# A change to a kernel

A Trainium2 kernel in Tile for eight cores. Each change is traced through the code before it is run; then its result is given, and at the end why.

## The inputs

From the reference program:

~~~python
kernel_name = 'mk_sandwich_d1_jaxref_r4_b7be8c'
~~~

The reference program's inputs, by name, type and shape, before any split over the cores:

~~~text
L0_attn_x: bfloat16 [2, 4096, 256]
L0_attn_W_in: bfloat16 [1024, 256]
L0_attn_W_x: bfloat16 [34, 512]
L0_attn_W_dt: bfloat16 [512, 1]
L0_attn_b_dt: bfloat16 [512]
L0_attn_A_log: bfloat16 [512, 16]
L0_attn_B_bias: bfloat16 [16]
L0_attn_C_bias: bfloat16 [16]
L0_attn_B_norm_w: bfloat16 [16]
L0_attn_C_norm_w: bfloat16 [16]
L0_attn_rope_freqs: bfloat16 [8]
L0_attn_D: bfloat16 [512]
L0_attn_W_out: bfloat16 [256, 512]
L0_ffn_ln1_g: bfloat16 [256]
L0_ffn_ln1_b: bfloat16 [256]
L0_ffn_w1: bfloat16 [1024, 256]
L0_ffn_b1: bfloat16 [1024]
L0_ffn_ln2_g: bfloat16 [1024]
L0_ffn_ln2_b: bfloat16 [1024]
L0_ffn_w2: bfloat16 [256, 1024]
L0_ffn_b2: bfloat16 [256]
~~~

## The kernel

This version passes the check below. Parts that the changes do not touch are left out, as marked.

~~~python
import contextlib
import numpy as np
import concourse.bass as bass
from concourse import mybir
A = mybir.AluOpType
F = mybir.ActivationFunctionType
bf = mybir.dt.bfloat16
f32 = mybir.dt.float32
i32 = mybir.dt.int32
X = mybir.AxisListType.X
ENG = mybir.EngineType
NT = 9
NC = 1088
NP = 1090
SBS = [(0, 6), (6, 9)]
HALO = [48, 24, 24, 24] + [12] * 12
DECAY = 16.7
PIECES = [(64, 576), (576, 1088), (0, 64)]
def col(t):
    return 0 if t == 0 else 64 + 128 * (t - 1)
def input_shard_spec():
    return {}
def kernel(tc, ins, outs):
    nc = tc.nc
    V, S, G, T = nc.vector, nc.scalar, nc.gpsimd, nc.tensor
# ... lines 26 to 28 left out
    for r in range(8):
        tab[r, :, 0] = 1.0 if r % 4 == 0 else 0.0
        tab[r, :, 1] = 1.0 - tab[r, :, 0]
        for q in range(8):
            tab[r, :, 2 + q] = 1.0 if q // 4 == r // 4 and q < r else 0.0
    ftab = nc.inline_tensor(tab, name="ftab")
    pid = nc.sync.partition_id()
    es = contextlib.ExitStack()
    P = es.enter_context(tc.sbuf_pool(name="P", bufs=1))
    DR = es.enter_context(tc.tile_pool(name="DR", bufs=1, space=bass.MemoryType.DRAM))
    QF = es.enter_context(tc.sbuf_pool(name="QF", bufs=1))
    fs = contextlib.ExitStack()
    FP = fs.enter_context(tc.sbuf_pool(name="FP", bufs=1))
    F2 = fs.enter_context(tc.sbuf_pool(name="F2", bufs=3))
    PF = fs.enter_context(tc.psum_pool(name="PF", bufs=7))
    PW = fs.enter_context(tc.psum_pool(name="PW", bufs=1))
    def mm():
        return PF.tile([128, 512], f32, name="mm", tag="mm")
    def mmb():
        return PF.tile([128, 1024], bf, name="mmb", tag="mm")
    xt = P.tile([128, NT, 256], bf, name="xt")
# ... lines 50 to 54 left out
    fl = P.tile([128, 10], f32, name="fl")
    nc.sync.dma_start(out=fl[:], in_=ftab[bass.ds(pid, 1), :, :].rearrange("o p f -> (o p) f"))
    def vec(name, n, pool=P, eng=nc.sync):
        t = pool.tile([128, n], bf, name="v_" + name)
        eng.dma_start(out=t[:], in_=ins[name][:].rearrange("(c p) -> p c", p=128))
        return t
    def bc(name, o, eng=nc.sync):
        a = ins[name][:]
        eng.dma_start(out=o, in_=a.unsqueeze(0).to_broadcast([128, a.shape[0]]))
    Alog = FP.tile([128, 4, 16], bf, name="Alog")
    nc.scalar.dma_start(out=Alog[:], in_=ins["L0_attn_A_log"][:, :].rearrange("(c p) s -> p c s", p=128))
    WinT = FP.tile([128, 2, 1024], bf, name="WinT")
    nc.scalar.dma_start_transpose(WinT[:], ins["L0_attn_W_in"][:, :])
    w1T = FP.tile([128, 2, 1024], bf, name="w1T")
    w2T = FP.tile([128, 8, 256], bf, name="w2T")
    WoT = P.tile([128, 4, 256], bf, name="WoT")
# ... lines 71 to 73 left out
    wxn = FP.tile([34, 512], bf, name="wxn")
    nc.gpsimd.dma_start(out=wxn[:], in_=ins["L0_attn_W_x"][:, :])
    wdt = FP.tile([128, 4], bf, name="wdt")
# ... lines 77 to 83 left out
    bias32 = FP.tile([128, 32], bf, name="bias32")
    nw32 = FP.tile([128, 32], bf, name="nw32")
# ... lines 86 to 89 left out
    frq = FP.tile([128, 8], bf, name="frq")
    bc("L0_attn_rope_freqs", frq[:])
    Dd = vec("L0_attn_D", 4, FP)
    b2b = FP.tile([128, 256], bf, name="b2b")
    bc("L0_ffn_b2", b2b[:])
    ident = P.tile([128, 128], bf, name="ident")
    onesb = P.tile([128, 128], bf, name="onesb")
    V.memset(onesb[:], 1.0)
    G.affine_select(out=ident[:], in_=onesb[:], pattern=[[1, 128]], compare_op=A.is_equal, fill=0.0, base=0, channel_multiplier=-1)
    mhalf = P.tile([128, 32], f32, name="mhalf")
    V.memset(mhalf[:], -0.5)
    phalf = P.tile([128, 32], f32, name="phalf")
    V.memset(phalf[:], 0.5)
    onesf = P.tile([128, 128], f32, name="onesf")
    V.memset(onesf[:], 1.0)
    o512f = FP.tile([128, 128], f32, name="o512f")
    V.memset(o512f[:], 1.0 / 512)
    tri = FP.tile([128, 128], f32, name="tri")
    G.affine_select(out=tri[:], in_=onesf[:], pattern=[[1, 128]], compare_op=A.is_ge, fill=0.0, base=0, channel_multiplier=-1)
    ntop = FP.tile([128, 128], f32, name="ntop")
    V.memset(ntop[:], 0.0)
    V.memset(ntop[0:64, :], -1.0)
    o512 = FP.tile([128, 1], bf, name="o512")
    V.memset(o512[:], 1.0 / 512)
    xz = FP.tile([128, 256], bf, name="xz")
    V.memset(xz[:], 0.0)
    o1024 = P.tile([128, 128], bf, name="o1024")
    V.memset(o1024[:], 1.0 / 1024)
    xp = P.tile([128, 4, NP], bf, name="xp")
    sz = P.tile([128, 4, NP], bf, name="sz")
    dt16 = P.tile([128, 4, NP], bf, name="dt16")
    at = ax = QF.tile([128, 4, NP], bf, name="at", tag="qa")
    rr = QF.tile([128, 4, NP], bf, name="rr", tag="qb")
    rx = QF.tile([128, 4, NP], bf, name="rx", tag="qc")
    G.memset(dt16[:, :, NC:NP], 0.0)
    G.memset(rr[:, :, NC:NP], 0.0)
    mx = FP.tile([128, NT + 1], f32, name="mx")
    V.memset(mx[:, 0:1], 0.0)
    hl = P.tile([128, 64], f32, name="hl")
    V.memset(hl[:], 0.0)
    WxT = FP.tile([128, 4, 34], bf, name="WxT")
    WxB = FP.tile([128, 4, 2, 128], bf, name="WxB")
    wdtf = FP.tile([128, 4], f32, name="wdtf")
    bdtf = FP.tile([128, 4], f32, name="bdtf")
    def rpow(o, i, n, scale, eps, half, pool):
        t = pool.tile([128, 32], f32, name="rpt")
        V.tensor_scalar(t[:, 0:n], i, scale, eps, A.mult, A.add)
        G.tensor_tensor(o, t[:, 0:n], half[:, 0:n], A.pow)
    ms_ = tc.manual_schedule(engines={ENG.Activation, ENG.PE, ENG.Pool})
# ... lines 139 to 141 left out
    warm = PW.tile([128, 512], f32, name="warm", tag="mw")
    for _ in range(22):
        T.matmul(warm[:, 0:256], o1024[:], xz[:], start=True, stop=True)
    Ac = P.tile([128, 64], f32, name="Ac")
    S.activation(Ac[:], Alog[:].rearrange("p c s -> p (c s)"), F.Exp)
    epst = FP.tile([128, 1], f32, name="epst")
    V.memset(epst[:], 1e-5)
    S.preload_act_table(F.Sqrt)
    st = FP.tile([128, NT, 6], f32, name="st")
    mv = FP.tile([128, NT, 2], f32, name="mv")
    sd = FP.tile([128, NT], f32, name="sd")
    rs = FP.tile([128, NT], f32, name="rs")
    xnT = FP.tile([128, 2, NP], bf, name="xnT")
    V.memset(mv[:, 0, :], 1.0)
    def ln_stats(g_):
        for j in g_:
            q = 64 if j == 0 else 128
            V.bn_stats(st[0:q, j, :], xt[0:q, j, :])
            if j != g_[0]:
                i = g_[g_.index(j) - 1]
                q = 64 if i == 0 else 128
                V.bn_aggr(mv[0:q, i, :], st[0:q, i, :])
        q = 64 if g_[-1] == 0 else 128
        V.bn_aggr(mv[0:q, g_[-1], :], st[0:q, g_[-1], :])
    def ln_apply(js):
        p = mmb()
        o = 0
        for j in js:
            q = 64 if j == 0 else 128
            xn = F2.tile([128, 256], bf, name="xn")
            V.tensor_scalar(xn[0:q, :], xt[0:q, j, :], mv[0:q, j, 0:1], rs[0:q, j:j + 1], A.subtract, A.mult)
            for k in range(2):
                T.transpose(p[:, k * 512 + o:k * 512 + o + q], xn[0:q, k * 128:(k + 1) * 128], ident[0:q, 0:q])
            o += q
        pv = p[:].rearrange("p (k c) -> p k c", k=2)[:, :, 0:o]
        S.activation(xnT[:, :, col(js[0]):col(js[0]) + o], pv, F.Identity)
# ... lines 178 to 192 left out
    def proj1(e, a, b):
        p = mm()
        for k in range(2):
            T.matmul(p[:, 0:b - a], WinT[:, k, e * 128:(e + 1) * 128], xnT[:, k, a:b], start=k == 0, stop=k == 1)
        return p
    def psilu(ps_, dst, a, b, es_=range(4)):
        if b - a == 64:
            S.activation(dst[:, :, a:b], ps_[0][:, 0:256].rearrange("p (e n) -> p e n", e=4), F.Silu)
            return
        for e in es_:
            S.activation(dst[:, e, a:b], ps_[e][:, 0:b - a], F.Silu)
    def heat(n):
        w = mm()
        for _ in range(n):
            T.matmul(w[:, 0:256], o1024[:], xz[:], start=True, stop=True)
    absw = FP.tile([128, 4], f32, name="absw")
    def abs_sum(w, o):
        for i in range(2):
            V.tensor_reduce(absw[:, o + i:o + i + 1], w[:, i * 1024:(i + 1) * 1024], axis=X, op=A.add, apply_absolute_value=True)
# ... lines 212 to 241 left out
    W1g = P.tile([128, 2, 1024], bf, name="W1g")
    W2c = P.tile([128, 8, 257], bf, name="W2c")
    b1p = P.tile([128, 8], f32, name="b1p")
    cbc = P.tile([128, 256], f32, name="cbc")
    m1s = P.tile([128, 2], f32, name="m1s")
    t1 = FP.tile([128, 2, 1024], bf, name="t1")
    t2 = P.tile([128, 8, 256], bf, name="t2")
    w2x = FP.tile([128, 8, 256], bf, name="w2x")
    thr = FP.tile([128, 4], f32, name="thr")
    diagD = P.tile([128, 4, 128], bf, name="diagD")
    def pw():
        return PW.tile([128, 512], f32, name="mw", tag="mw")
    def flat(t):
        return t[:].rearrange("p a b -> p (a b)")
    def tern(src, tmp, tn, idx, eng=V):
        eng.tensor_scalar(tmp, src, thr[:, 2 + idx:3 + idx], None, A.is_lt)
        eng.tensor_scalar(tn, src, thr[:, idx:idx + 1], None, A.is_gt)
        eng.tensor_tensor(tn, tn, tmp, A.subtract)
    be2b = FP.tile([128, 8, 128], bf, name="be2b")
    g2f = P.tile([128, 8], f32, name="g2f")
    Ddf = P.tile([128, 4], f32, name="Ddf")
    g1f = FP.tile([128, 2], f32, name="g1f")
    G.tensor_copy(be2b[:], be2[:].unsqueeze(2).to_broadcast([128, 8, 128]))
    psilu(proj(0, *PIECES[2]), xp, *PIECES[2])
    th = FP.tile([128, NC], f32, name="th")
    lam = P.tile([128, NC], bf, name="lam")
    acc = FP.tile([128, 8], f32, name="acc")
    frqf = FP.tile([128, 8], f32, name="frqf")
    RT = P.tile([128, NT, 34], bf, name="RT")
    bn = FP.tile([128, NT, 32], f32, name="bn")
    sq = FP.tile([128, NT, 32], f32, name="sq")
    ms = FP.tile([128, 2 * NT], f32, name="ms")
    r2 = FP.tile([128, 2 * NT], f32, name="r2")
    lb = lam[:].unsqueeze(1)
    def products(a, b, la, lz, eng):
        eng.tensor_tensor(at[:, :, a:b], dt16[:, :, a:b], lb[:, :, a:b].to_broadcast([128, 4, b - a]), A.mult)
        eng.tensor_tensor(rr[:, :, a:b], dt16[:, :, a:b], at[:, :, a:b], A.subtract)
    def products2(a, b, la, lz, eng):
        eng.tensor_tensor(rx[:, :, la:lz], rr[:, :, la + 1:lz + 1], xp[:, :, la:lz], A.mult)
        eng.tensor_tensor(ax[:, :, a:b], at[:, :, a:b], xp[:, :, a:b], A.mult)
    def gates(k, a, b):
        pl = mm()
        for c in range(4):
            T.matmul(pl[:, 0:b - a], WxB[:, c, 1, :], xp[:, c, a:b], start=c == 0, stop=c == 3)
        S.activation(th[:, a:b], pl[:, 0:b - a], F.Tanh, scale=0.5)
        pd = mm()
        for c in range(4):
            T.matmul(pd[:, 0:b - a], WxB[:, c, 0, :], xp[:, c, a:b], start=c == 0, stop=c == 3)
        return pd
# ... lines 291 to 301 left out
    rm1 = FP.tile([128, 1], f32, name="rm1")
# ... lines 303 to 329 left out
    accr = FP.tile([128, 1], f32, name="accr")
    V.tensor_reduce(accr[:], acc[:], axis=X, op=A.add)
    ptot = PW.tile([128, 512], f32, name="mw", tag="mw")
# ... lines 333 to 337 left out
    win = FP.tile([128, 3, 4], f32, name="win")
    wa = FP.tile([128, 4, 16], f32, name="wa")
    worst = FP.tile([128, 1], f32, name="worst")
    isbad = FP.tile([128, 1], f32, name="isbad")
    badi = P.tile([1, 1], i32, name="badi")
    Av = Ac[:].rearrange("p (c s) -> p c s", s=16)
    for i, (h, s0, s1) in enumerate(((48, 0, 1), (24, 1, 4), (12, 4, 16))):
# ... lines 345 to 348 left out
    tot = P.tile([128, 1], f32, name="tot")
    V.tensor_copy(tot[:], ptot[:, 0:1])
    tots = P.tile([128, 8, 1], f32, name="tots")
# ... lines 352 to 359 left out
    md = FP.tile([128, NT], f32, name="md")
# ... lines 361 to 364 left out
    pc = PW.tile([128, 512], f32, name="mw", tag="mw")
# ... lines 366 to 375 left out
    MG = float(1.5 * 2 ** 23)
    dg = P.tile([128, NT, 17, 128], bf, name="dg")
    def exact_state():
        FB = ff.enter_context(tc.sbuf_pool(name="FB", bufs=1))
        G_ = FB.tile([128, 64], f32, name="fG")
        cum0 = FB.tile([128, 1], f32, name="fcum")
        first = FB.tile([128, 1], f32, name="ffirst")
# ... lines 383 to 386 left out
        with tc.For_i(0, (me % 4) * 16, 1) as i:
            B1 = 65
            xb = FB.tile([128, 256], bf, name="fx")
            nc.sync.dma_start(out=xb[0:B1, :], in_=x[bass.ds(nc.s_assert_within((me - me % 4) * 1024 + i * 64, 0, 7104), B1), :])
            fst = FB.tile([128, 6], f32, name="fst")
            fmv = FB.tile([128, 2], f32, name="fmv")
            fr = FB.tile([128, 1], f32, name="fr")
# ... lines 394 to 397 left out
            fxn = FB.tile([128, 256], bf, name="fxn")
# ... lines 399 to 402 left out
            fxT = FB.tile([128, 2, 128], bf, name="fxT")
# ... lines 404 to 408 left out
            fxp = FB.tile([128, 4, 128], bf, name="fxp")
# ... lines 410 to 414 left out
            fla = FB.tile([128, 128], f32, name="fla")
# ... lines 416 to 419 left out
            fdt = FB.tile([128, 4, 128], bf, name="fdt")
            for c in range(4):
                S.activation(fdt[:, c, 0:B1], p[:, 0:B1], F.Softplus, scale=wdtf[:, c:c + 1], bias=bdtf[:, c:c + 1])
            fat = FB.tile([128, 4, 128], bf, name="fat")
            frr = FB.tile([128, 4, 128], bf, name="frr")
# ... lines 425 to 427 left out
            frx = FB.tile([128, 4, 64], bf, name="frx")
# ... lines 429 to 433 left out
            fwT = FB.tile([64, 512], bf, name="fwT")
# ... lines 435 to 440 left out
            fmd = FB.tile([64, 1], f32, name="fmd")
            V.tensor_copy(fmd[:], p[0:64, 16:17])
            fb = FB.tile([64, 16], f32, name="fb")
# ... lines 444 to 447 left out
            fcu = FB.tile([64, 1], f32, name="fcu")
            V.tensor_tensor(fcu[:], p[0:64, 0:1], cum0[0:64, :], A.add)
            V.tensor_tensor(cum0[:], cum0[:], p[:, 1:2], A.add)
            fsq = FB.tile([64, 16], f32, name="fsq")
            fms = FB.tile([64, 1], f32, name="fms")
# ... lines 453 to 457 left out
            fan = FB.tile([64, 2, 8], f32, name="fan")
            fkk = FB.tile([64, 2, 8], f32, name="fkk")
            fsc = FB.tile([64, 2, 8], f32, name="fsc")
# ... lines 461 to 463 left out
            V.tensor_tensor(fan[:], fan[:], fkk[:], A.subtract)
            S.activation(fsc[:], fan[:], F.Sin, scale=float(2 * np.pi * (1 - 2e-7)))
            fq = [FB.tile([64, 8], f32, name=f"fq{t}") for t in range(4)]
            f2 = fb[:].rearrange("p (s t) -> p s t", t=2)
            V.tensor_tensor(fq[0][:], f2[:, :, 0], fsc[:, 1], A.mult)
            V.tensor_tensor(fq[1][:], f2[:, :, 1], fsc[:, 0], A.mult)
            V.tensor_tensor(fq[2][:], f2[:, :, 0], fsc[:, 0], A.mult)
            V.tensor_tensor(fq[3][:], f2[:, :, 1], fsc[:, 1], A.mult)
            fR = FB.tile([64, 16], bf, name="fR")
            fo = fR[:].rearrange("p (s t) -> p s t", t=2)
            V.tensor_tensor(fo[:, :, 0], fq[0][:], fq[1][:], A.subtract)
            V.tensor_tensor(fo[:, :, 1], fq[2][:], fq[3][:], A.add)
            fdg = FB.tile([64, 16, 64], bf, name="fdg")
            G.affine_select(out=fdg[:], in_=fR[:].unsqueeze(2).to_broadcast([64, 16, 64]), pattern=[[0, 16], [1, 64]], compare_op=A.is_equal, fill=0.0, base=0, channel_multiplier=-1)
            for c in range(4):
                fg = FB.tile([128, 16, 64], bf, name="fg")
                for h in range(2):
                    p = mm()
                    for s in range(8):
                        k = c * 16 + h * 8 + s
                        T.matmul(p[:, s * 64:(s + 1) * 64], fwT[:, c * 128:(c + 1) * 128], fdg[:, h * 8 + s, :], start=True, stop=True)
                        fE = FB.tile([128, 64], f32, name="fE")
                        S.activation(fE[:], fdt[:, c, 0:64], F.Exp, scale=Ac[:, k:k + 1])
                        V.tensor_tensor_scan(fg[:, h * 8 + s, :], fE[:], p[:, s * 64:(s + 1) * 64], G_[:, k:k + 1], A.mult, A.add)
                V.tensor_copy(G_[:, c * 16:(c + 1) * 16], fg[:, :, 63])
# ... lines 489 to 492 left out
    with tc.If(bad != 0):
        with contextlib.ExitStack() as ff:
            exact_state()
    G.tensor_scalar(W1g[:, 0, :], t1[:, 0, :], g1f[:, 0:1], None, A.mult)
    pmk = FP.tile([128, 8], f32, name="pmk")
    V.tensor_tensor(pmk[:], fl[:, 2:10], tots[:].rearrange("p r o -> p (r o)"), A.mult)
    off = FP.tile([128, 1], f32, name="off")
    V.tensor_reduce(off[:], pmk[:], axis=X, op=A.add)
    ang = FP.tile([128, 2, NT, 8], f32, name="ang")
    kk = FP.tile([128, 2, NT, 8], f32, name="kk")
    V.scalar_tensor_tensor(ang[:, 0], pc[:, 0:NT].unsqueeze(2).to_broadcast([128, NT, 8]), off[:], frqf[:].unsqueeze(1).to_broadcast([128, NT, 8]), A.add, A.mult)
    V.tensor_scalar(ang[:, 1], ang[:, 0], 0.25, None, A.add)
    V.tensor_scalar(kk[:], ang[:], MG, MG, A.add, A.subtract)
    V.tensor_tensor(ang[:], ang[:], kk[:], A.subtract)
    wT = P.tile([128, NT, 512], bf, name="wT")
    rT = P.tile([128, NT, 512], bf, name="rT")
    def wt(j, p):
        q = 64 if j == 0 else 128
        js = slice(col(j), col(j) + q)
        for c in range(4):
            T.matmul(p[0:q, c * 128:(c + 1) * 128], ax[:, c, js], ident[:], start=True, stop=False)
            T.matmul(p[0:q, c * 128:(c + 1) * 128], rx[:, c, js], ident[:], start=False, stop=True)
        S.activation(wT[0:q, j, :], p[0:q, :], F.Identity)
    def rt(js, p):
        for i, j in enumerate(js):
            for c in range(4):
                T.transpose(p[:, i * 512 + c * 128:i * 512 + (c + 1) * 128], rx[:, c, col(j):col(j) + 128], ident[:])
        S.activation(rT[:, js[0]:js[0] + len(js), :].rearrange("p j d -> p (j d)"), p[:, 0:len(js) * 512], F.Identity)
    sc = FP.tile([128, 2, NT, 8], f32, name="sc")
    S.preload_act_table(F.Sin)
    S.activation(sc[:], ang[:], F.Sin, scale=float(2 * np.pi * (1 - 2e-7)))
    S.preload_act_table(F.Exp)
    for j in (1, 2, 3, 4, 5, 0):
        wt(j, mm())
    bv = bn[:].rearrange("p j (b s) -> p (j b) s", b=2)
    V.tensor_tensor(bv, bv, r2[:].unsqueeze(2).to_broadcast([128, 2 * NT, 16]), A.mult)
    cb = FP.tile([128, NT, 16], f32, name="cb")
    tern(flat(w2T)[:, 1024:2048], flat(w2x)[:, 1024:2048], flat(t2)[:, 1024:2048], 1)
    V.tensor_scalar(W1g[:, 1, :], t1[:, 1, :], g1f[:, 1:2], None, A.mult)
    V.scalar_tensor_tensor(cb[:], bn[:, :, 0:16], -1.0, bn[:, :, 16:32], A.mult, A.mult)
    m1 = FP.tile([128, NT, 2, 8], f32, name="m1")
    m2 = FP.tile([128, NT, 2, 8], f32, name="m2")
    m3 = FP.tile([128, NT, 2, 8], f32, name="m3")
    m4 = FP.tile([128, NT, 2, 8], f32, name="m4")
    bq = bn[:].rearrange("p j (b s t) -> p j b s t", b=2, t=2)
    ev, od = bq[:, :, :, :, 0], bq[:, :, :, :, 1]
    cs = sc[:, 1].unsqueeze(2).to_broadcast([128, NT, 2, 8])
    sn = sc[:, 0].unsqueeze(2).to_broadcast([128, NT, 2, 8])
    rB = RT[:, :, 0:16].rearrange("p j (s t) -> p j s t", t=2)
    rC = RT[:, :, 17:33].rearrange("p j (s t) -> p j s t", t=2)
# ... lines 543 to 549 left out
    V.tensor_tensor(rC[:, :, :, 1], m3[:, :, 1], m4[:, :, 1], A.add)
    def diag(j, s0, s1):
        G.affine_select(out=dg[:, j, s0:s1, :], in_=RT[:, j, s0:s1].unsqueeze(2).to_broadcast([128, s1 - s0, 128]), pattern=[[0, s1 - s0], [1, 128]], compare_op=A.is_equal, fill=0.0, base=0, channel_multiplier=-1)
    for s0 in (0, 2):
        for j in (0, 1, 2):
            V.tensor_tensor(dg[:, j, s0:s0 + 2, :], ident[:].unsqueeze(1).to_broadcast([128, 2, 128]), RT[:, j, s0:s0 + 2].unsqueeze(2).to_broadcast([128, 2, 128]), A.mult)
        for j in (3, 4, 5):
            diag(j, s0, s0 + 2)
    cbr = FP.tile([128, NT], f32, name="cbr")
    V.tensor_reduce(cbr[:], cb[:], axis=X, op=A.add)
    V.tensor_copy(RT[:, :, 16], cbr[:])
    cb1 = mm()
    for m in range(8):
        for k in range(2):
# ... lines 564 to 566 left out
    cdr = DR.tile([16, 1024], bf, name="cdr")
    ct = FP.tile([16, 1024], bf, name="ct")
    p = mmb()
    for j in range(8):
        T.transpose(p[0:16, j * 128:(j + 1) * 128], RT[:, j + 1, 17:33], ident[:])
    V.tensor_copy(ct[:], p[0:16, :])
    nc.sync.dma_start(out=cdr[:, :], in_=ct[:])
    V.scalar_tensor_tensor(b1p[:], b1[:], rm1[:], cb1[:, 0:8], A.mult, A.add)
    V.scalar_tensor_tensor(cbc[:], cb1[:, 256:512], m1s[:, 1:2], b2b[:], A.mult, A.add)
    for s0, s1 in ((4, 8), (8, 12), (12, 17)):
        for j in range(SBS[0][1]):
            diag(j, s0, s1)
    md_.__exit__(None, None, None)
    fs.close()
    Q = es.enter_context(tc.sbuf_pool(name="Q", bufs=1, reuse_waits="tile"))
    R2 = es.enter_context(tc.sbuf_pool(name="R2", bufs=2, reuse_waits="tile"))
    R3 = es.enter_context(tc.sbuf_pool(name="R3", bufs=3, reuse_waits="tile"))
    PV = es.enter_context(tc.psum_pool(name="PV", bufs=2, reuse_waits="tile"))
    PY = es.enter_context(tc.psum_pool(name="PY", bufs=1, reuse_waits="tile"))
    PS = es.enter_context(tc.psum_pool(name="PS", bufs=2, reuse_waits="tile"))
    W0 = col(SBS[0][1])
    def banks(a, b):
        r = []
        while a < b:
            e = min(b, (a // 512 + 1) * 512)
            r.append((a, e))
            a = e
        return r
    YG = [None, None]
    class Block:
        def __init__(self, bi):
            self.bi = bi
            t0, t1 = SBS[bi]
            self.t0, self.t1 = t0, t1
            self.c0, self.c1 = col(t0), col(t1)
            self.n = self.c1 - self.c0
            self.m0 = 64 if bi == 0 else 0
            self.nm = self.n - self.m0
            self.ta = max(t0, 1)
            self.Cb = {}
            self.ys = [None] * 4
            self.gs = {}
            self.es = {}
            self.made = 0
        def load_c(self, s0):
            c = self.Cb[s0] = R2.tile([128, 4, W0 - 64], bf, name="Cb", bufs=5)
            a = self.c0 + self.m0 - 64
            nc.sync.dma_start(out=c[:, :, 0:self.nm], in_=cdr[s0:s0 + 4, a:a + self.nm].unsqueeze(0).to_broadcast([128, 4, self.nm]))
        def accumulate(self, i):
            c, s0 = i // 4, (i % 4) * 4
            nm, m0, c0 = self.nm, self.m0, self.c0
            if s0 == 0:
                y = self.ys[c] = PY.tile([128, 1024], f32, name="y")
                for a, b in banks(0, nm):
                    T.matmul(y[:, a:b], diagD[:, c, :], xp[:, c, c0 + m0 + a:c0 + m0 + b], start=True, stop=False)
                for j in range(self.ta, self.t1):
                    a = col(j) - c0 - m0
                    T.matmul(y[:, a:a + 128], rT[:, j, c * 128:(c + 1) * 128], dg[:, j, 16, :], start=False, stop=False)
            y, g = self.ys[c], self.gs.pop(i)
            for s in range(4):
                for a, b in banks(0, nm):
                    T.matmul(y[:, a:b], ident[:], g[:, s, m0 + a:m0 + b], start=False, stop=s0 + s == 15)
            if s0 == 12:
                V.tensor_tensor(YG[self.bi][:, c, 0:nm], y[:, 0:nm], sz[:, c, c0 + m0:self.c1], A.mult)
        def decay(self, k):
            bi, n = self.bi, self.n
            for t in range(self.made, min(k + 1 + (0 if bi == 0 else 3), 64)):
                b0 = 64 - HALO[t % 16] if bi == 0 else 0
                if bi == 0:
                    E = R3.tile([128, W0], f32, name="E")
                else:
                    E = R3.tile([128, n], f32, name="E1", bufs=5)
                S.activation(E[:, b0:n], dt16[:, t // 16, self.c0 + b0:self.c1], F.Exp, scale=Ac[:, t:t + 1])
                self.es[t] = E
                self.made = t + 1
            return self.es.pop(k)
        def group(self, i, mid, slot):
            bi, n, m0, c0 = self.bi, self.n, self.m0, self.c0
            c, s0 = i // 4, (i % 4) * 4
            cs_ = slice(c * 128, (c + 1) * 128)
            vo = 64 if bi == 0 else 0
            if c == 0:
                self.load_c(s0)
            g = self.gs[i] = R3.tile([128, 4, W0], bf, name="g")
            for s in range(s0, s0 + 4):
                k = c * 16 + s
                b0 = 64 - HALO[s] if bi == 0 else 0
                v = PV.tile([128, 1024], f32, name="v")
                if bi == 0:
                    T.matmul(v[:, vo + b0:vo + 64], wT[0:64, 0, cs_], dg[0:64, 0, s, b0:64], start=True, stop=True)
                for j in range(self.ta, self.t1):
                    a = col(j) - c0 + vo
                    T.matmul(v[:, a:a + 128], wT[:, j, cs_], dg[:, j, s, :], start=True, stop=True)
                E = self.decay(k)
                V.tensor_tensor_scan(g[:, s - s0, b0:n], E[:, b0:n], v[:, vo + b0:vo + n], hl[:, k:k + 1], A.mult, A.add)
                if s == s0 + 1:
                    mid()
                slot()
            if bi == 0:
                V.tensor_copy(hl[:, c * 16 + s0:c * 16 + s0 + 4], g[:, :, n - 1])
            eng = V if (bi, i) == (len(SBS) - 1, 15) else G
            eng.tensor_tensor(g[:, :, m0:n], g[:, :, m0:n], self.Cb[s0][:, :, 0:self.nm], A.mult)
    def tail(bi):
        yg = YG[bi]
        t0, t1 = SBS[bi]
        t0 = max(t0, 1)
        nt = t1 - t0
        npad = nt * 128
        N0 = SBS[0][1] - 1
        def small(name, *shape):
            return R2.tile([128] + list(shape), f32, name=name)
        def mm():
            return PS.tile([128, 512], f32, name="mm", tag="mm")
        xu = QF.tile([128, 2, N0, 256], f32, name="xu", tag="qb")
        x1, u = xu[:, 0], xu[:, 1]
        xm = QF.tile([128, 2, N0 * 256], bf, name="xm", tag="qc")
        x2T, mine = xm[:, 0].rearrange("p (k c) -> p k c", k=2), xm[:, 1].rearrange("p (j c) -> p j c", j=N0)
        st = small("tst", N0, 6)
        mv = small("tmv", N0, 2)
# ... lines 686 to 690 left out
        xns = R2.tile([128, N0, 256], bf, name="xns", bufs=1)
        pairs = [(j0, min(j0 + 2, nt)) for j0 in range(0, nt, 2)]
        pp = {}
        def s1(j0, j1):
            p = pp[j0] = mm()
            for j in range(j0, j1):
                o = (j - j0) * 256
                for c in range(4):
                    T.matmul(p[:, o:o + 256], yg[:, c, j * 128:(j + 1) * 128], WoT[:, c, :], start=c == 0, stop=c == 3)
        def s2(j0, j1):
            p = pp[j0]
            for j in range(j0, j1):
                o = (j - j0) * 256
                V.bn_stats(st[:, j, :], p[:, o:o + 256])
            for j in range(j0, j1):
                V.bn_aggr(mv[:, j, :], st[:, j, :])
            rpow(rs[:, j0:j1], mv[:, j0:j1, 1], j1 - j0, 1.0, 1e-5, mhalf, R2)
        def s3(j0, j1):
            p = pp.pop(j0)
            for j in range(j0, j1):
                o = (j - j0) * 256
                V.scalar_tensor_tensor(x1[:, j, :], p[:, o:o + 256], rs[:, j:j + 1], xt[:, t0 + j, :], A.mult, A.add)
            for j in range(j0, j1):
                V.bn_stats(st2[:, j, :], x1[:, j, :])
            for j in range(j0, j1):
                V.bn_aggr(mv2[:, j, :], st2[:, j, :])
            rpow(rsb[:, j0:j1], mv2[:, j0:j1, 1], j1 - j0, 1.0 + 1e-5, 1e-10, mhalf, R2)
            V.tensor_tensor(sm[:, 8, j0:j1], mv[:, j0:j1, 0], rs[:, j0:j1], A.mult)
        def s4(j0, j1):
            V.scalar_tensor_tensor(nb[:, j0:j1], mv2[:, j0:j1, 0], -1.0, rsb[:, j0:j1], A.mult, A.mult)
        def s5(j0, j1):
            for j in range(j0, j1):
                S.activation(xns[:, j, :], x1[:, j, :], F.Identity, scale=rsb[:, j:j + 1], bias=nb[:, j:j + 1])
        def s6(j0, j1):
            p = PS.tile([128, 1024], bf, name="mmb", tag="mm")
            n = (j1 - j0) * 128
            for j in range(j0, j1):
                for k in range(2):
                    T.transpose(p[:, k * 256 + (j - j0) * 128:k * 256 + (j - j0 + 1) * 128], xns[:, j, k * 128:(k + 1) * 128], ident[:])
            S.activation(x2T[:, :, j0 * 128:j1 * 128], p[:, 0:512].rearrange("p (k c) -> p k c", k=2)[:, :, 0:n], F.Identity)
        sm = R2.tile([128, 10, N0], f32, name="sm")
        stages = [s1, s2, s3, s4, s5, s6]
        order = list(enumerate(stages))
        if bi == 0:
            order.reverse()
        for t in range(len(pairs) + len(stages) - 1):
            for d, f in order:
                if 0 <= t - d < len(pairs):
                    f(*pairs[t - d])
            yield
        a = QF.tile([128, 8, N0 * 128], bf, name="a", tag="qa")
        jk = R2.tile([128, 128], bf, name="jk")
        mv3 = small("mv3", N0, 2)
        st3 = small("st3", N0, 6)
        pf = {}
        def f1(j):
            js = slice(j * 128, (j + 1) * 128)
            for h in range(2):
                p = mm()
                for m in range(4):
                    T.matmul(p[:, m * 128:(m + 1) * 128], b1q[:], sel[:, 4 * h + m:4 * h + m + 1].to_broadcast([16, 128]), start=True, stop=False)
                    for k in range(2):
                        T.matmul(p[:, m * 128:(m + 1) * 128], W1g[:, k, (4 * h + m) * 128:(4 * h + m + 1) * 128], x2T[:, k, js], start=False, stop=k == 1)
                S.activation(a[:, 4 * h:4 * h + 4, js], p[:].rearrange("p (m c) -> p m c", m=4), F.Gelu, scale=m1s[:, 0:1])
        def f2(j):
            p = pf[j] = mm() if bi == 0 else PV.tile([128, 1024], f32, name="v")
            js = slice(j * 128, (j + 1) * 128)
            for m in range(8):
                T.matmul(p[:, 0:257], a[:, m, js], W2c[:, m, :], start=m == 0, stop=m == 7)
            for m in range(8):
                T.matmul(p[:, 384:512], a[:, m, js], a[:, m, js], start=m == 0, stop=m == 7)
        def f3(j):
            p = pf[j]
            V.tensor_scalar(sm[:, 0, j:j + 1], p[:, 256:257], 1.0 / 1024, None, A.mult)
            V.scalar_tensor_tensor(jk[:], p[:, 384:512], 1.0 / 1024, ident[:], A.mult, A.mult, accum_out=sm[:, 1, j:j + 1])
            V.tensor_tensor(sm[:, 2, j:j + 1], sm[:, 0, j:j + 1], sm[:, 0, j:j + 1], A.mult)
            V.tensor_tensor(sm[:, 3, j:j + 1], sm[:, 1, j:j + 1], sm[:, 2, j:j + 1], A.subtract)
            V.tensor_scalar(sm[:, 3, j:j + 1], sm[:, 3, j:j + 1], 0.0, 1e-5, A.max, A.add)
            G.tensor_tensor(sm[:, 4, j:j + 1], sm[:, 3, j:j + 1], phalf[:, 0:1], A.pow)
        def f4(j):
            p = pf.pop(j)
            V.scalar_tensor_tensor(u[:, j, :], cbc[:], sm[:, 4, j:j + 1], p[:, 0:256], A.mult, A.add)
            V.bn_stats(st3[:, j, :], u[:, j, :])
            V.bn_aggr(mv3[:, j, :], st3[:, j, :])
            V.scalar_tensor_tensor(sm[:, 5, j:j + 1], sm[:, 3, j:j + 1], 1e-5, mv3[:, j, 1:2], A.mult, A.add)
            G.tensor_tensor(sm[:, 6, j:j + 1], sm[:, 5, j:j + 1], mhalf[:, 0:1], A.pow)
        def f5(j):
            V.scalar_tensor_tensor(sm[:, 9, j:j + 1], mv3[:, j, 0:1], sm[:, 6, j:j + 1], sm[:, 8, j:j + 1], A.mult, A.add)
            V.tensor_scalar(u[:, j, :], u[:, j, :], sm[:, 6, j:j + 1], sm[:, 9, j:j + 1], A.mult, A.subtract)
            V.tensor_tensor(mine[:, j, :], u[:, j, :], x1[:, j, :], A.add)
        if bi == 0:
            for j in range(nt + 1):
                if j < nt:
                    f1(j)
                yield
                yield
                if j:
                    f2(j - 1)
                yield
                if j:
                    f3(j - 1)
                yield
                yield
                if j:
                    f4(j - 1)
                yield
                yield
                if j:
                    f5(j - 1)
            every = DR.tile([8, nt, 128, 256], bf, name="every")
            dst = every[:].rearrange("r j p d -> p r j d")
            with tc.collective(replica_groups=[list(range(8))], shared_outs=[every[:]], sems=1) as cc:
                (recv,) = cc.sems
                cc.remote_dma_broadcast_einops(dst, mine[:, 0:nt, :], remote_sem=recv, repeat="R p j d -> S p R j d")
                for _ in range(6):
                    yield
                cc.wait_inc(recv, 16, acquire=[every[:]])
            nc.sync.dma_start(out=out.rearrange("(r j p) d -> r (j p d)", r=8, p=128)[:, (t0 - 1) * 32768:(t1 - 1) * 32768], in_=every[:].rearrange("r j p d -> r (j p d)"))
            yield
        else:
            ov = out.rearrange("(r j p) d -> p r j d", r=8, p=128)[:, :, t0 - 1:t1 - 1, :]
            dst = dg[:, 0:3].rearrange("p j s c -> p (j s c)")[:, 0:2048 * nt].rearrange("p (j r d) -> p j r d", r=8, j=nt)
            with tc.collective(replica_groups=[list(range(8))], shared_outs=[dst], sems=nt) as cc:
                def f6(j):
                    f5(j)
                    cc.remote_dma_broadcast_einops(dst[:, j], mine[:, j, :], remote_sem=cc.sems[j], repeat="R p d -> S p R d")
                steps = [f1, f2, f3, f4, f6]
                for t in range(nt + len(steps) - 1):
                    for d, f in enumerate(steps):
                        if 0 <= t - d < nt:
                            f(t - d)
                for j in range(nt):
                    cc.wait_inc(cc.sems[j], 16, acquire=[dst[:, j]])
            for j in range(nt):
                nc.sync.dma_start(out=ov[:, :, j, :], in_=dst[:, j])
    def l_diag():
        for c in range(4):
            S.activation(diagD[:, c, :], ident[:], F.Identity, scale=Ddf[:, c:c + 1])
    def l_w2():
        for m in range(8):
            S.activation(t2[:, m, :], t2[:, m, :], F.Identity, scale=g2f[:, m:m + 1])
    nmw = P.tile([128, 256], bf, name="nmw")
    def l_mean():
        p = PS.tile([128, 512], f32, name="mm", tag="mm")
        for m in range(8):
            T.matmul(p[:, 0:256], o1024[:], t2[:, m, :], start=m == 0, stop=m == 7)
        S.activation(nmw[:], p[:, 0:256], F.Identity, scale=-1.0)
    def l_w2c(m):
        p = PS.tile([128, 512], f32, name="mm", tag="mm")
        for i in range(2):
            T.matmul(p[:, i * 256:(i + 1) * 256], ident[:], t2[:, m + i, :], start=True, stop=False)
            T.matmul(p[:, i * 256:(i + 1) * 256], ident[:], nmw[:], start=False, stop=True)
        S.activation(W2c[:, m:m + 2, 0:256], p[:].rearrange("p (a b) -> p a b", a=2), F.Identity)
    def mmq(dt_=f32):
        return PS.tile([128, 512 if dt_ is f32 else 1024], dt_, name="mmq", tag="mm")
    late = {q: [] for q in range(16)}
    late[0] = [l_diag, lambda: rt((1, 2), mmq(bf))]
    late[1] = [lambda: rt((3, 4), mmq(bf)), lambda: rt((5,), mmq(bf))]
    b1h = P.tile([128, 16], bf, name="b1h")
    b1q = P.tile([16, 128], bf, name="b1q")
    sel = P.tile([16, 8], bf, name="sel")
    def l_b1():
        G.tensor_copy(b1h[:, 0:8], b1p[:])
        G.tensor_tensor(b1h[:, 8:16], b1p[:], b1h[:, 0:8], A.subtract)
        G.tensor_tensor(sel[:], ident[0:16, 0:8], ident[0:16, 8:16], A.add)
    def l_b1q():
        p = mmq(bf)
        T.transpose(p[0:16, 0:128], b1h[:], ident[:])
        S.activation(b1q[:], p[0:16, 0:128], F.Identity)
    late[2].append(l_b1)
    late[9].append(l_b1q)
    late[3].append(l_w2)
    late[4].append(l_mean)
    for m in range(0, 8, 2):
        late[5 + m // 2].append(lambda m=m: l_w2c(m))
    prod = []
    def late_mul(out, x0, x1):
        return lambda: G.tensor_tensor(out, x0, x1, A.mult)
    e0, e1 = col(SBS[1][0]), NC
    for h in range(2):
        hs = slice(2 * h, 2 * h + 2)
        prod.append(late_mul(at[:, hs, e0 + 1:e1], dt16[:, hs, e0 + 1:e1], lb[:, :, e0 + 1:e1].to_broadcast([128, 2, e1 - e0 - 1])))
        prod.append(lambda hs=hs: G.tensor_tensor(rr[:, hs, e0 + 1:e1], dt16[:, hs, e0 + 1:e1], at[:, hs, e0 + 1:e1], A.subtract))
        prod.append(late_mul(rx[:, hs, e0:e1], rr[:, hs, e0 + 1:e1 + 1], xp[:, hs, e0:e1]))
        prod.append(late_mul(ax[:, hs, e0 + 1:e1], at[:, hs, e0 + 1:e1], xp[:, hs, e0 + 1:e1]))
    for q, f in enumerate(prod):
        late[2 + q].append(f)
    for i, j in enumerate(range(*SBS[1])):
        late[10 + 2 * i].append(lambda j=j: diag(j, 0, 9))
        late[11 + 2 * i].append(lambda j=j: diag(j, 9, 17))
        late[12 + i].append(lambda j=j: wt(j, mmq()))
    late[14].append(lambda: rt((6, 7), mmq(bf)))
    late[15].append(lambda: rt((8,), mmq(bf)))
    blocks = [Block(0), Block(1)]
    YG[0] = Q.tile([128, 4, col(SBS[0][1]) - 64], bf, name="yg0")
    YG[1] = Q.tile([128, 4, NC - col(SBS[1][0])], bf, name="yg1")
    with contextlib.nullcontext():
        side = [iter(())]
        def slot():
            next(side[0], None)
        for q in range(32):
            blk, i = blocks[q // 16], q % 16
            def mid():
                if q >= 2:
                    blocks[(q - 2) // 16].accumulate((q - 2) % 16)
                if q == 17:
                    side[0] = tail(0)
            blk.group(i, mid, slot)
            for f in late.get(q, ()):
                f()
        blocks[1].accumulate(14)
        blocks[1].accumulate(15)
        for _ in side[0]:
            pass
        S.preload_act_table(F.Gelu)
        for _ in tail(1):
            pass
    ms_.__exit__(None, None, None)
    es.close()
~~~

## The check

Each version is built for the chip and then run in the instruction-level simulator with its race detector on. The run must end, and the outputs must be finite and agree with the reference within bounds. A version can fail by a data race, a semaphore race, a deadlock, NaN or inf, wrong values, a read of memory that it has not written, or a refusal by the build. The simulator fills memory that was never written with NaN and refuses most reads of bytes that still belong to an earlier tile. Tile gives a tile its slot at its first write; tiles of one tag take their slots in the order in which the code first writes them, while other ready work may be reordered; a deadlock over slots is found when the kernel is built.

## Change 1, to the kernel above

~~~diff
--- before.py
+++ after.py
@@ -13,6 +13,8 @@
 NC = 1088
 NP = 1090
 SBS = [(0, 6), (6, 9)]
+E1B = 7
+HEAT = (128, 128)
 HALO = [48, 24, 24, 24] + [12] * 12
 DECAY = 16.7
 PIECES = [(64, 576), (576, 1088), (0, 64)]
@@ -581,9 +583,11 @@
     Q = es.enter_context(tc.sbuf_pool(name="Q", bufs=1, reuse_waits="tile"))
     R2 = es.enter_context(tc.sbuf_pool(name="R2", bufs=2, reuse_waits="tile"))
     R3 = es.enter_context(tc.sbuf_pool(name="R3", bufs=3, reuse_waits="tile"))
-    PV = es.enter_context(tc.psum_pool(name="PV", bufs=2, reuse_waits="tile"))
     PY = es.enter_context(tc.psum_pool(name="PY", bufs=1, reuse_waits="tile"))
     PS = es.enter_context(tc.psum_pool(name="PS", bufs=2, reuse_waits="tile"))
+    vs = contextlib.ExitStack()
+    RE = [vs.enter_context(tc.sbuf_pool(name="RE", bufs=4, reuse_waits="tile")), None]
+    PV = [vs.enter_context(tc.psum_pool(name="PV", bufs=2, reuse_waits="tile")), None]
     W0 = col(SBS[0][1])
     def banks(a, b):
         r = []
@@ -593,6 +597,7 @@
             a = e
         return r
     YG = [None, None]
+    pend = []
     class Block:
         def __init__(self, bi):
             self.bi = bi
@@ -615,27 +620,37 @@
         def accumulate(self, i):
             c, s0 = i // 4, (i % 4) * 4
             nm, m0, c0 = self.nm, self.m0, self.c0
-            if s0 == 0:
+            g = self.gs[i]
+            def part(*ss):
+                y = self.ys[c]
+                for s in ss:
+                    for a, b in banks(0, nm):
+                        T.matmul(y[:, a:b], ident[:], g[:, s, m0 + a:m0 + b], start=False, stop=s0 + s == 15)
+            def first():
                 y = self.ys[c] = PY.tile([128, 1024], f32, name="y")
                 for a, b in banks(0, nm):
                     T.matmul(y[:, a:b], diagD[:, c, :], xp[:, c, c0 + m0 + a:c0 + m0 + b], start=True, stop=False)
+            def second():
+                y = self.ys[c]
                 for j in range(self.ta, self.t1):
                     a = col(j) - c0 - m0
                     T.matmul(y[:, a:a + 128], rT[:, j, c * 128:(c + 1) * 128], dg[:, j, 16, :], start=False, stop=False)
-            y, g = self.ys[c], self.gs.pop(i)
-            for s in range(4):
-                for a, b in banks(0, nm):
-                    T.matmul(y[:, a:b], ident[:], g[:, s, m0 + a:m0 + b], start=False, stop=s0 + s == 15)
+            def done():
+                self.gs.pop(i)
+                V.tensor_tensor(YG[self.bi][:, c, 0:nm], self.ys[c][:, 0:nm], sz[:, c, c0 + m0:self.c1], A.mult)
+            if s0 == 0:
+                return [[first], [second, lambda: part(0)], [lambda: part(1)], [lambda: part(2, 3)]]
             if s0 == 12:
-                V.tensor_tensor(YG[self.bi][:, c, 0:nm], y[:, 0:nm], sz[:, c, c0 + m0:self.c1], A.mult)
+                return [[lambda: part(0)], [lambda: part(1)], [lambda: part(2)], [lambda: part(3), lambda: pend.append(done)]]
+            return [[lambda k=k: part(k)] for k in range(4)]
         def decay(self, k):
             bi, n = self.bi, self.n
-            for t in range(self.made, min(k + 1 + (0 if bi == 0 else 3), 64)):
+            for t in range(self.made, min(k + 1 + (1 if bi == 0 else E1B - 2), 64)):
                 b0 = 64 - HALO[t % 16] if bi == 0 else 0
                 if bi == 0:
-                    E = R3.tile([128, W0], f32, name="E")
+                    E = RE[0].tile([128, W0], f32, name="E")
                 else:
-                    E = R3.tile([128, n], f32, name="E1", bufs=5)
+                    E = RE[1].tile([128, n], f32, name="E1")
                 S.activation(E[:, b0:n], dt16[:, t // 16, self.c0 + b0:self.c1], F.Exp, scale=Ac[:, t:t + 1])
                 self.es[t] = E
                 self.made = t + 1
@@ -651,16 +666,18 @@
             for s in range(s0, s0 + 4):
                 k = c * 16 + s
                 b0 = 64 - HALO[s] if bi == 0 else 0
-                v = PV.tile([128, 1024], f32, name="v")
+                v = PV[bi].tile([128, 1024 if bi == 0 else 512], f32, name="v")
                 if bi == 0:
                     T.matmul(v[:, vo + b0:vo + 64], wT[0:64, 0, cs_], dg[0:64, 0, s, b0:64], start=True, stop=True)
                 for j in range(self.ta, self.t1):
                     a = col(j) - c0 + vo
                     T.matmul(v[:, a:a + 128], wT[:, j, cs_], dg[:, j, s, :], start=True, stop=True)
                 E = self.decay(k)
+                h0, h1 = (768, 768 + HEAT[0]) if bi == 0 else (384, 384 + HEAT[1])
+                if h1 > h0:
+                    T.matmul(v[:, h0:h1], ident[:], wT[:, 1, 0:h1 - h0], start=True, stop=True)
                 V.tensor_tensor_scan(g[:, s - s0, b0:n], E[:, b0:n], v[:, vo + b0:vo + n], hl[:, k:k + 1], A.mult, A.add)
-                if s == s0 + 1:
-                    mid()
+                mid(s - s0)
                 slot()
             if bi == 0:
                 V.tensor_copy(hl[:, c * 16 + s0:c * 16 + s0 + 4], g[:, :, n - 1])
@@ -737,23 +754,29 @@
             for d, f in order:
                 if 0 <= t - d < len(pairs):
                     f(*pairs[t - d])
+            if bi and t == len(pairs) - 1:
+                w = PV[1].tile([128, 512], f32, name="v")
+                for _ in range(12):
+                    T.matmul(w[:], ident[:], wT[:, 1, :], start=True, stop=True)
             yield
         a = QF.tile([128, 8, N0 * 128], bf, name="a", tag="qa")
         jk = R2.tile([128, 128], bf, name="jk")
         mv3 = small("mv3", N0, 2)
         st3 = small("st3", N0, 6)
         pf = {}
-        def f1(j):
-            js = slice(j * 128, (j + 1) * 128)
-            for h in range(2):
+        def f1(j0, j1):
+            n = (j1 - j0) * 128
+            w = 512 // n
+            js = slice(j0 * 128, j1 * 128)
+            for h in range(0, 8, w):
                 p = mm()
-                for m in range(4):
-                    T.matmul(p[:, m * 128:(m + 1) * 128], b1q[:], sel[:, 4 * h + m:4 * h + m + 1].to_broadcast([16, 128]), start=True, stop=False)
+                T.matmul(p[:], b1q[:], sel[:, h:h + w].unsqueeze(2).to_broadcast([16, w, n]), start=True, stop=False)
+                for m in range(w):
                     for k in range(2):
-                        T.matmul(p[:, m * 128:(m + 1) * 128], W1g[:, k, (4 * h + m) * 128:(4 * h + m + 1) * 128], x2T[:, k, js], start=False, stop=k == 1)
-                S.activation(a[:, 4 * h:4 * h + 4, js], p[:].rearrange("p (m c) -> p m c", m=4), F.Gelu, scale=m1s[:, 0:1])
+                        T.matmul(p[:, m * n:(m + 1) * n], W1g[:, k, (h + m) * 128:(h + m + 1) * 128], x2T[:, k, js], start=False, stop=k == 1 and m == w - 1)
+                S.activation(a[:, h:h + w, js], p[:].rearrange("p (m c) -> p m c", m=w), F.Gelu, scale=m1s[:, 0:1])
         def f2(j):
-            p = pf[j] = mm() if bi == 0 else PV.tile([128, 1024], f32, name="v")
+            p = pf[j] = mm() if bi == 0 else PV[1].tile([128, 512], f32, name="v")
             js = slice(j * 128, (j + 1) * 128)
             for m in range(8):
                 T.matmul(p[:, 0:257], a[:, m, js], W2c[:, m, :], start=m == 0, stop=m == 7)
@@ -779,24 +802,25 @@
             V.tensor_scalar(u[:, j, :], u[:, j, :], sm[:, 6, j:j + 1], sm[:, 9, j:j + 1], A.mult, A.subtract)
             V.tensor_tensor(mine[:, j, :], u[:, j, :], x1[:, j, :], A.add)
         if bi == 0:
-            for j in range(nt + 1):
-                if j < nt:
-                    f1(j)
+            for g in range(len(pairs) + 1):
+                if g < len(pairs):
+                    f1(*pairs[g])
+                r = range(*pairs[g - 1]) if g else ()
                 yield
                 yield
-                if j:
-                    f2(j - 1)
-                yield
-                if j:
-                    f3(j - 1)
-                yield
-                yield
-                if j:
-                    f4(j - 1)
-                yield
-                yield
-                if j:
-                    f5(j - 1)
+                for j in r:
+                    f2(j)
+                    yield
+                    f3(j)
+                    yield
+                    yield
+                    f4(j)
+                    yield
+                for j in r:
+                    f5(j)
+                if not g:
+                    for _ in range(8):
+                        yield
             every = DR.tile([8, nt, 128, 256], bf, name="every")
             dst = every[:].rearrange("r j p d -> p r j d")
             with tc.collective(replica_groups=[list(range(8))], shared_outs=[every[:]], sems=1) as cc:
@@ -814,7 +838,9 @@
                 def f6(j):
                     f5(j)
                     cc.remote_dma_broadcast_einops(dst[:, j], mine[:, j, :], remote_sem=cc.sems[j], repeat="R p d -> S p R d")
-                steps = [f1, f2, f3, f4, f6]
+                for j0, j1 in pairs:
+                    f1(j0, j1)
+                steps = [f2, f3, f4, f6]
                 for t in range(nt + len(steps) - 1):
                     for d, f in enumerate(steps):
                         if 0 <= t - d < nt:
@@ -888,18 +914,33 @@
         side = [iter(())]
         def slot():
             next(side[0], None)
+        todo = []
         for q in range(32):
             blk, i = blocks[q // 16], q % 16
-            def mid():
-                if q >= 2:
-                    blocks[(q - 2) // 16].accumulate((q - 2) % 16)
-                if q == 17:
+            if q == 16:
+                vs.close()
+                RE[1] = es.enter_context(tc.sbuf_pool(name="RE1", bufs=E1B, reuse_waits="tile"))
+                PV[1] = es.enter_context(tc.psum_pool(name="PV1", bufs=4, reuse_waits="tile"))
+            if q >= 2:
+                todo += blocks[(q - 2) // 16].accumulate((q - 2) % 16)
+            def mid(k):
+                while pend:
+                    pend.pop(0)()
+                if todo:
+                    for f in todo.pop(0):
+                        f()
+                if q == 18 and k == 0:
                     side[0] = tail(0)
             blk.group(i, mid, slot)
             for f in late.get(q, ()):
                 f()
-        blocks[1].accumulate(14)
-        blocks[1].accumulate(15)
+        todo += blocks[1].accumulate(14) + blocks[1].accumulate(15)
+        for t in todo:
+            while pend:
+                pend.pop(0)()
+            for f in t:
+                f()
+        pend.pop(0)()
         for _ in side[0]:
             pass
         S.preload_act_table(F.Gelu)
~~~

### Trace

1. The hunks in order.
 - Constants: `E1B = 7`, `HEAT = (128, 128)`.
 - Pools: `PV` moves after `PS`. `RE` (4 slots) and `PV[0]` go on a separate stack `vs`.
 - A list `pend` is added.
 - `accumulate` now returns four lists of closures. The YG write becomes `done`, queued on `pend`.
 - `decay` looks further ahead and takes E from `RE`.
 - `group`: v is 512 columns wide for block 1, a filler matmul is added, and `mid` is called on each s.
 - tail: 12 filler matmuls for `bi == 1`; `f1` works on a pair of tiles; `f2` uses `PV[1]`; the yields are rearranged; tail(1) emits all f1 first.
 - Driver: at q 16 `vs` closes and RE1 and PV1 open. `todo` is drained one list per s, and tail(0) starts at q 18, k 0.

2. Space.
 - PSUM before q 16: PV 2 x 4 KiB is 4 banks, PY `[128, 1024]` f32 is 2, PS is 2, total 8. From q 16: PV1 is 4 x 2 KiB, 4 banks, total 8 again.
 - SBUF: the old E tags held 3 x 2816 + 5 x 1536 = 16128 bytes. Now RE holds 4 x 2816 = 11264, and RE1 holds 7 x 1536 = 10752 after RE has gone. The need shrinks.

3. Does `vs.close()` close pools out of order? RE and PV are the last pools opened, and nothing opens between them and q 16. RE1 and PV1 then join `es`. `RE[1]` and `PV[1]` are `None` only while q < 16, and block 1 groups and tail(1) are their only users. tail(0) f2 takes `mm()`. Both new pools carry `reuse_waits="tile"`, so the first E1 or v waits for the old holders, whose last readers are the scans of q 15.

4. Slots of E.
 - Block 0, k = 0: t runs over 0 and 1. In the middle, k = 20 adds t = 21, so two are live in 4 slots. At k = 63 the bound 64 stops it.
 - Block 1, k = 0: t = 0..5. k = 10 adds t = 15 in the slot of t = 8, whose scan was emitted two steps before. Six are live in 7.
 - ScalarE therefore waits only on a scan already emitted; no cycle arises.

5. Filler in `group`.
 - Block 0: scan reads `v[:, vo + b0:vo + n]`, at most column 768. The filler writes 768:896 of the 1024.
 - Block 1: matmuls and scan use 0:384; filler 384:512 fits the 512.
 - Its start=True clears written-bits of the bank, and the Trainium skill's PSUM page says that bits are cleared and not data. Every earlier matmul in v is start and stop in one, and nothing accumulates there afterwards, so no sum is lost.
 - The filler precedes the scan on the same tile, so Tile's same-bank ordering keeps TensorE and VectorE apart.
 - Its operands: `ident`, and `wT[:, 1, ...]`, written on all 128 partitions by `wt(1, ...)` before the main loop.

6. Balance of `todo`.
 - Each q >= 2 adds four lists, and four `mid` calls pop them. At q = 2, k = 0 runs `first`; k = 1 runs `second` and part(0); k = 2 part(1); k = 3 part(2, 3). The diag term, the rT term and parts 0..3 all appear once.
 - For s0 = 12, parts 0..3 run singly and `stop` is true only for s = 3.
 - After q = 31 the list is empty; accumulate(14) and (15) add eight, the loop runs them, and `pend.pop(0)()` runs the last `done`.

7. Who uses y and g, and when?
 - i = 3 finishes at q = 5, k = 3. Its `done` is emitted at q = 6, k = 0, before `first` of c = 1 takes the single PY slot: the `while pend` loop stands above the pop. At q = 18, k = 0 the same holds for block 0's c = 3, and only then is `side[0] = tail(0)` set, so s1 reads a written yg0.
 - g has 3 slots. The scan of q takes the slot of q - 3, whose parts were emitted in q - 1. TensorE gets those before the v matmuls of q. The G multiply of q - 2 also precedes the parts at q.
 - Keeping `gs` entries longer is only a Python reference; releases depend on accessors.

8. Sources of `second` and `first`: diagD after group 0, rT for tiles 1..5 after groups 0 and 1, all before q = 2. For tiles 6..8, rT comes at late[14] and late[15] and dg column 16 at late[11], [13], [15]; they are read at q = 18.

9. The new `f1`.
 - Pair of two: n = 256, w = 2, h = 0, 2, 4, 6. Single tile: n = 128, w = 4, h = 0, 4. Each p has 512 columns, one bank.
 - The rhs `sel[:, h:h + w].unsqueeze(2).to_broadcast([16, w, n])` streams w * n = 512 columns, each sel column repeated n times, matching block m of p. The output is two-dimensional and the rhs three; the element counts agree, and the zero inner step was already used by the old sel broadcast.
 - start=True now covers the whole bank once, setting the bits of all columns. The W1g matmuls with start=False add. Does the missing stop on blocks m < w - 1 matter? The PSUM page says `last_mm` has no observable effect, and the final matmul of the bank carries it.
 - Gelu reads `(m c)` with m = w into `a[:, h:h + w, js]`, shape [128, w, n]. x2T for both tiles of the pair was written by s6.

10. PS slots in tail(0). The f1 tiles of pair g come when every f4 of pair g - 2 has been emitted; with g, f2(j) to f4(j) holds one tile at a time. Both slots circulate. No late work remains for q >= 16, so nothing else takes PS.

11. tail(0) yields: 8 for the stages, then 10, 10, 10 and 6, then 6 and 1, making 51. Slots from q 18 to 31 are 56, and the drain loop covers any remainder. All f5 precede the broadcast of `mine`.

12. tail(1).
 - nt = 3, pairs (0, 2) and (2, 3). The 12 fillers write a 512-column PV1 tile that nothing reads.
 - f2 writes 0:257 and 384:512 of a 512-column tile. At t = 2, f2(2) is emitted before f4(0): three live in 4 slots.
 - Each cc.sems[j] is still incremented by one broadcast and awaited at 16; that part is unchanged. f6 calls f5(j) before sending, and f1 for every tile precedes f2.

13. Omitted parts (exact_state, proj, W2c column 256) are not altered by the diff. No fault survived. The riskiest access is the bank-wide bias matmul in `f1` with a three-dimensional rhs. It closes on `T.matmul(p[:], b1q[:], sel[:, h:h + w].unsqueeze(2)..., start=True, stop=False)`, which sets every column before the adds. Next is the y hand-over, closed by `while pend` above `todo.pop(0)`. The forecast is a pass, with some doubt left on builder treatment of shapes and mid-stack pool reuse.

Verdict before the run: it passes the check (chance of passing: 82 in 100).

### Result

The version passed the check.

## Why change 1 passed

A near version deadlocked:

~~~text
concourse.bass_interp.DeadlockException: Deadlock detected!
Tile g_2317 (needed by I-2328, InstTensorScalarPtr from kernel.py::678) is waiting for a slot of tag 'g' (without tag= or offset=, a tile's tag is its name) of pool 'R3' (bufs=3); all of that tag's slots are held by g_2109, g_2175, g_2241.
Tile v_2349 (needed by I-2350, InstMatmult from kernel.py::670) is waiting for a slot of tag 'v' (without tag= or offset=, a tile's tag is its name) of pool 'PV' (bufs=2); all of that tag's slots are held by v_2318, v_2336.
If the tiles on a line above must be live at the same time, raise bufs= for their tag or give some of them another tag.
[cut]
~~~

From that version to this one:

~~~diff
--- before.py
+++ after.py
@@ -598,4 +598,5 @@
         return r
     YG = [None, None]
+    pend = []
     class Block:
         def __init__(self, bi):
@@ -641,5 +642,5 @@
                 return [[first], [second, lambda: part(0)], [lambda: part(1)], [lambda: part(2, 3)]]
             if s0 == 12:
-                return [[lambda: part(0)], [lambda: part(1)], [lambda: part(2)], [lambda: part(3)], [done]]
+                return [[lambda: part(0)], [lambda: part(1)], [lambda: part(2)], [lambda: part(3), lambda: pend.append(done)]]
             return [[lambda k=k: part(k)] for k in range(4)]
         def decay(self, k):
@@ -924,4 +925,6 @@
                 todo += blocks[(q - 2) // 16].accumulate((q - 2) % 16)
             def mid(k):
+                while pend:
+                    pend.pop(0)()
                 if todo:
                     for f in todo.pop(0):
@@ -934,6 +937,9 @@
         todo += blocks[1].accumulate(14) + blocks[1].accumulate(15)
         for t in todo:
+            while pend:
+                pend.pop(0)()
             for f in t:
                 f()
+        pend.pop(0)()
         for _ in side[0]:
             pass
~~~

The easiest place to break is the balance of `todo`. Each group appends the lists of one `accumulate` and pops one list per `mid`, four in all. The version closes because every return has four lists: for s0 == 12 the last is `[lambda: part(3), lambda: pend.append(done)]`, and `while pend` emits `done` at the next `mid`, before the next `first` takes PY's single slot.

The near version returned a fifth list, `[done]`. Counted from the code, the backlog is 1 after q = 5, 2 after q = 9 and 3 after q = 13. At q = 15 the first scan needs the g slot of group 12. That group's last reader, `part(2, 3)`, is then popped only in `mid(2)`, behind the third v matmul on TensorE. The third v needs a slot that the first scan must free.

The message shows the two waits of that cycle: g_2317 waits on three held g slots, and v_2349 waits for pool PV, held by v_2318 and v_2336. The message names no group, but PV with bufs=2 is block 0's pool, and by the count group 15 is the only one of block 0 whose g slot is released behind the third v matmul. The message says that a tile waits while all slots of its tag are held; that a slot stays held until the last access to its tile is Tile's release rule.

The trace in hindsight. The forecast was right. Steps 6 and 7 decided it: four lists added and four popped per group, `done` emitted before `first`, and the parts of q - 3 emitted in q - 1, before the scan of q takes their g slot. Recounted: 16128, 11264 and 10752 bytes, six live E tiles in 7 slots, 51 yields against 56 slots all agree with the code. No step rested on left-out lines. The doubts of step 13, how the builder treats the three-dimensional rhs and the pools reopened in mid-stack, are settled for the build and the simulator; a chip run is not run.

To carry over. When deferred work is queued and drained at a fixed rate per group, count the lists added against the lists popped over all groups, since one extra list every four groups can push a tile's last reader behind an instruction that itself waits, through another slot, for the write that needs the reader's slot.
